# A change to a kernel

A Trainium2 kernel in raw Bass. Each change is traced through the code before it is run; then its result is given, and at the end why.

## The inputs

From the reference program:

~~~python
kernel_name = 'mk_decoder_postln_d1_seqx_r8_1b9ce9'
~~~

The reference program's inputs, by name, type and shape:

~~~text
x: float32 [32, 64, 512]
ctx_4096: float32 [32, 64, 512]
mask_BxSxS2_ff1: float32 [32, 64, 64]
L0_attn_Wq: float32 [512, 512]
L0_attn_bq: float32 [512]
L0_attn_Wk: float32 [512, 512]
L0_attn_bk: float32 [512]
L0_attn_Wv: float32 [512, 512]
L0_attn_bv: float32 [512]
L0_attn_Wo: float32 [512, 512]
L0_attn_bo: float32 [512]
L0_xattn_wq: float32 [512, 4096]
L0_xattn_wk: float32 [512, 1024]
L0_xattn_wv: float32 [512, 1024]
L0_xattn_wo: float32 [4096, 512]
L0_ffn_gate_w: float32 [16, 512]
L0_ffn_bias: float32 [16]
L0_ffn_Wg: float32 [16, 256, 512]
L0_ffn_Wu: float32 [16, 256, 512]
L0_ffn_Wd: float32 [16, 512, 256]
L0_ffn_Sg: float32 [256, 512]
L0_ffn_Su: float32 [256, 512]
L0_ffn_Sd: float32 [512, 256]
~~~

## The kernel

This version passes the check below. Parts that the changes do not touch are left out, as marked.

~~~python
import concourse.bass as bass
from concourse import mybir
from contextlib import ExitStack
F32, F16, BF16, U32 = mybir.dt.float32, mybir.dt.float16, mybir.dt.bfloat16, mybir.dt.uint32
ALU, ACT, AX = mybir.AluOpType, mybir.ActivationFunctionType, mybir.AxisListType
B, S, D = 32, 64, 512
T = B * S
P = 128
NT = T // P
TQ = 4
NQ = NT // TQ
QT = TQ * P
# ... lines 13 to 17 left out
NE, TOPK, FI = 16, 4, 256
IB = FI // P
ST = P
PICKS = T * TOPK
NTILES = 80
assert NTILES >= (PICKS + NE * (ST - 1)) // ST
COLS = NTILES + 4
RING = 4
DUMMY = 5
EW = KD * 2 * FI + IB * D
# ... lines 28 to 42 left out
    def mark(self, instruction, name, step, also=()):
# ... lines 44 to 62 left out
def events(per_step, extra=(), steps=NQ):
    out = []
    for q in range(steps):
        for name in per_step:
            out.append((q, name))
# ... lines 68 to 71 left out
def build(nc, x, xT, cT, maskf, wqT, wkT, wvT, b3, woT, bo, xwq, xwk, xwv, xwo,
# ... lines 73 to 75 left out
    with top:
# ... lines 77 to 80 left out
        bank = [top.enter_context(nc.psum_tensor(f"bank{n}", [P, 512], F32)) for n in range(8)]
# ... lines 82 to 84 left out
        ident = sb("ident", [P, P])
# ... lines 86 to 101 left out
        def split_on_pool(pool, chain, raw, hi, lo, scale=None):
            if scale:
                chain(pool.tensor_scalar(raw, raw, scale, None, ALU.mult))
            chain(pool.tensor_copy(hi, raw))
            chain(pool.tensor_tensor(lo, raw, hi, ALU.subtract))
        def chained(eng, s):
            n = [0]
            def chain(m):
                n[0] += 1
                m.then_inc(s, 1)
                eng.wait_ge(s, n[0])
            return chain
        def layernorm(tag, last, prefetch=None, prepare=None):
            with ExitStack() as ctx:
# ... lines 116 to 127 left out
                def _(dve):
# ... lines 129 to 137 left out
                    with dve.Fori(0, NQ) as i:
# ... lines 139 to 146 left out
                        for j in range(TQ if not last else 0):
                            dve.wait_ge(AC.sem, AC.value(f"hi{j}", r))
                            tok = bass.ds(i * QT + j * P, P)
                            DV.mark(dve.tensor_tensor(xl[:, :, tok], bank[j][:, :].rearrange("p (k t) -> p k t", k=KD),
                                                      xh[:, :, tok], ALU.subtract), f"lo{j}", r)
# ... lines 152 to 185 left out
                def _(pe):
# ... lines 187 to 189 left out
                    with pe.Fori(0, NQ) as i:
                        r = Step(i, 0)
                        for j in range(TQ):
                            pe.wait_ge(DV.sem, DV.value(f"norm{j}", r))
                            pe.wait_ge(DV.sem, before(DV, f"lo{j}", r))
                            for k in range(KD):
                                mm = pe.transpose(bank[j][:, k * P:(k + 1) * P], xn[j][:, k * P:(k + 1) * P], ident[:, :])
                            PE.mark(mm, f"turn{j}", r)
        class NormSteps:
# ... lines 199 to 212 left out
            def root(self, act, c, n):
                rows = slice(c * TQ, (c + n) * TQ)
                self.wait(act, self.DV, f"ag{c + n - 1}")
                self.AC.mark(act.activation(rstd[:, rows, :], mv[:, rows, 1:2], ACT.Sqrt, bias=eps[:, :]), f"sq{c}", self.now)
            def inverse(self, dve, c, n):
                rows = slice(c * TQ, (c + n) * TQ)
# ... lines 219 to 223 left out
            def guess(self, dve, c):
                rows = slice(c * TQ, c * TQ + TQ)
# ... lines 226 to 230 left out
            def inverse_root(self, pool, c):
                rows = slice(c * TQ, c * TQ + TQ)
# ... lines 233 to 246 left out
            def norm(self, act, c, timeline, event):
                self.wait(act, timeline, event)
                for t in range(c * TQ, c * TQ + TQ):
                    self.AC.mark(act.activation(acc[:, t, :], acc[:, t, :], ACT.Identity, bias=shift[:, t, 0:1], scale=rstd[:, t, 0:1]),
                                 f"no{c}.{t % TQ}", self.now)
            def rows_on_pool(self, pool, c, t, rows_h, rows_l):
                row = acc[:, c * TQ + t, :]
                self.wait(pool, self.AC, f"no{c}.{t}")
                self.PO.mark(pool.tensor_copy(rows_h[:, t, :], row), f"hi{c}.{t}", self.now)
                self.wait(pool, self.PO, f"hi{c}.{t}")
                self.PO.mark(pool.tensor_tensor(rows_l[:, t, :], row, rows_h[:, t, :], ALU.subtract), f"lo{c}.{t}", self.now)
            def turn_whole(self, pe, c, t, b):
                self.wait(pe, self.AC, f"no{c}.{t}")
                for k in range(KD):
                    mm = pe.transpose(b[:, k * P:(k + 1) * P], acc[:, c * TQ + t, k * P:(k + 1) * P], ident[:, :])
                self.PE.mark(mm, f"tu{c}.{t}", self.now)
            def high(self, act, c, t, b):
                tok = slice((c * TQ + t) * P, (c * TQ + t + 1) * P)
                self.wait(act, self.PE, f"tu{c}.{t}")
                self.AC.mark(act.activation(xh[:, :, tok], b[:, :].rearrange("p (k t) -> p k t", k=KD), ACT.Copy), f"hi{c}.{t}", self.now)
            def low(self, dve, c, t, b):
                tok = slice((c * TQ + t) * P, (c * TQ + t + 1) * P)
                self.wait(dve, self.AC, f"hi{c}.{t}")
                self.DV.mark(dve.tensor_tensor(xl[:, :, tok], b[:, :].rearrange("p (k t) -> p k t", k=KD), xh[:, :, tok], ALU.subtract),
                             f"lo{c}.{t}", self.now)
            def turn(self, pe, c, t, b, rows_h, rows_l):
                o = b[:, :].bitcast(F16)
                self.wait(pe, self.PO, f"lo{c}.{t}")
                for part, rows in enumerate((rows_h, rows_l)):
                    for k in range(KD):
                        col = (part * KD + k) * P
                        mm = pe.transpose(o[:, col:col + P], rows[:, t, k * P:(k + 1) * P], identh[:, :])
                self.PE.mark(mm, f"tu{c}.{t}", self.now)
            def turned(self, act, c, t, b):
                tok = slice((c * TQ + t) * P, (c * TQ + t + 1) * P)
                self.wait(act, self.PE, f"tu{c}.{t}")
                self.AC.mark(act.activation(xhl[:, :, :, tok], b[:, :].bitcast(F16).rearrange("p (a k t) -> p a k t", a=2, k=KD),
                                            ACT.Copy), f"cp{c}.{t}", self.now)
        def numbered(name, c, ts=range(TQ)):
            return [f"{name}{c}.{t}" for t in ts]
        def three_pass(pe, out_ap, pairs, start=True, stop=True):
            n = len(pairs)
            for m, (ah, al, bh, bl) in enumerate(pairs):
                pe.matmul(out_ap, ah, bh, start=start and m == 0, stop=False)
                pe.matmul(out_ap, ah, bl, start=False, stop=False)
                mm = pe.matmul(out_ap, al, bh, start=False, stop=stop and m == n - 1)
            return mm
        def self_attention(prefetch_ctx, next_front, next_out, ln):
            NG, FW = H1 // HG, 3 * P
            VW = HD1 + 1
            with ExitStack() as ctx:
                def b(name, shape, dt=F32):
                    return sb("sa_" + name, shape, dt, ctx)
                raw_f, wf_h, wf_l = (blocks(z, KD)(FW) for z in (raw_front, front_h, front_l))
                flat_f = [z[:, 0:KD * FW] for z in (raw_front, front_h, front_l)]
                raw_o, wo_h, wo_l = raw_out[:, 0:D], out_h[:, 0:D], out_l[:, 0:D]
# ... lines 303 to 309 stand in the diff
                mx, rs = b("mx", [P, 4, 8]), b("rs", [P, 2, 16, 1])
                vh, vl = b("vh", [P, TQ, P], F16), b("vl", [P, TQ, P], F16)
                vbh, vbl = (b(n, [P, 2, TQ, 4, 2, VW], F16) for n in ("vbh", "vbl"))
                pth, ptl = b("pth", [P, 4, TQ, P], F16), b("ptl", [P, 4, TQ, P], F16)
                at = b("at", [P, TQ, P])
                oh, ol = b("oh", [P, QT], F16), b("ol", [P, QT], F16)
                rows_h, rows_l = b("rows_h", [P, TQ, D], F16), b("rows_l", [P, TQ, D], F16)
                lower, upper = slice(0, KD * FW), slice(KD * FW, FRONT)
                s_rf, s_ro, s_cn, s_rb = sem("sa_s_rf"), sem("sa_s_ro"), sem("sa_s_cn"), sem("sa_s_rb")
                s_q0h, s_q0l, s_xq = (sem("sa_" + n) for n in ("s_q0h", "s_q0l", "s_xq"))
                s_st = [sem(f"sa_first{h}") for h in range(2)]
                s_acc = [sem(f"sa_rows{n}") for n in range(NQ)]
                s_pre_a, s_pre_v, s_zero, s_mask, s_bias = (sem("sa_" + n) for n in ("pre_a", "pre_v", "zero", "mask", "s_bias"))
                SB, PTB, PVB = [bank[2], bank[3]], [bank[4], bank[5]], [bank[6], bank[7]]
                home = {"k": bank[0], "q": bank[1], "v": bank[0], "oT": bank[1],
                        "w0": bank[0], "w1": bank[1], "w2": bank[6], "w3": bank[7]}
                J4 = range(4)
                PE = Timeline(sem("sa_pe"), events(["k", "pt0", "pt1", "q", "pt2", "pt3", "s0", "s1", "pv0", "pv1", "v", "oT",
                                                    "s2", "s3", "w0", "w1", "w2", "w3"]), NG,
                              ["pt0", "pt1", "pt2", "pt3", "pv0", "pv1", "oT", "w0", "w1", "w2", "w3"])
                AC = Timeline(sem("sa_act"), events(["kh", "pe0", "pe1", "ke", "qh", "ko", "pe2", "pe3", "ex0", "ex1", "vh", "oh",
                                                     "vb", "ex2", "ex3"], [(3, "oh", ["wfh"]), (0, "ex3", ["woh"])]), NG,
                              ["pe0", "pe1", "pe2", "pe3", "oh"])
                DV = Timeline(sem("sa_dve"), events(["kl", "pl0", "pl1", "ql", "pl2", "pl3", "mx0", "sb0", "mx1", "sb1",
                                                     "rc0", "no0", "rc1", "no1", "vl", "ol", "w0", "mx2", "w1", "sb2", "mx3", "sb3",
                                                     "w2", "w3"], [(3, "ol", ["wfl"]), (0, "w3", ["wol"])]), NG,
                              ["pl0", "pl1", "pl2", "pl3", "rc0", "no0", "rc1", "no1", "ol", "w0", "w1", "w2", "w3"])
                PO = Timeline(sem("sa_pool"), events(["vb"]), NG)
                freed = {"k": ("w0", 1), "q": ("w1", 1), "v": ("kl", 0)}
                block = ctx.enter_context(nc.Block())
                def gbank(pe, name, st):
                    event, back = freed[name]
                    pe.wait_ge(DV.sem, DV.value(event, st, back))
                    return home[name]
                def pair_block(out, v, e, b2):
                    return (out[64 * e:64 * e + 64, b2, :, :, e, 0:HD1],
                            v[64 * b2:64 * b2 + 64, :, :].rearrange("p t (j e d) -> p t j e d", j=4, e=2)[:, :, :, e, :])
                def turned_in(st, j):
                    return SB[j - 2] if st.i is None and j >= 2 else PTB[j % 2]
                def group_bias(n, i):
                    return bias[:, n, bass.ds(i, 1)]
                def back_group(st, i):
                    return NG - 1 if st.i is None else (i + NG - 1) % NG if st.q == 0 else i
                @block.sync
                def _(sp):
                    def front_weights(g):
                        for n, w in enumerate((wkT, wqT, wvT)):
                            sp.dma_start(raw_f[:, :, n * P:(n + 1) * P],
                                         w.rearrange("(k p) n -> p k n", p=P)[:, :, bass.ds(g * P, P)]).then_inc(s_rf, 16)
                    for h in range(2):
                        sp.dma_start(stage[0][:, 2 * h:2 * h + 2, :],
                                     xT.rearrange("(k p) t -> p k t", p=P)[:, 2 * h:2 * h + 2, 0:QT]).then_inc(s_st[h], 16)
                    front_weights(0)
                    sp.dma_start(ident[:, :], eye).then_inc(s_cn, 16)
                    sp.dma_start(caus[:, :], causal).then_inc(s_cn, 16)
                    sp.dma_start(par[:, :], parity).then_inc(s_cn, 16)
                    sp.dma_start(rawb[:, :, :], b3).then_inc(s_rb, 16)
                    sp.dma_start(raw_o, woT[0:P, :]).then_inc(s_ro, 16)
                    sp.wait_ge(s_pre_v, 1)
                    with sp.Fori(0, NG - 1) as i:
                        front_weights(i + 1)
                        sp.wait_ge(DV.sem, DV.value("wol", Step(i, 0)))
                        met(sp)
                        sp.dma_start(raw_o, woT[bass.ds((i + 1) * P, P), :]).then_inc(s_ro, 16)
                        sp.wait_ge(DV.sem, DV.value("wfl", Step(i, 3)))
                        met(sp)
                    next_front(sp, s_rf)
                    sp.wait_ge(DV.sem, DV.value("wol", Step(NG - 1, 0)))
                    next_out(sp)
                    sp.wait_ge(s_ro, 16 * NG)
                def split_front_hi(act):
                    return act.activation(flat_f[1], flat_f[0], ACT.Copy, scale=WS)
                def split_front_lo(dve):
                    return dve.scalar_tensor_tensor(flat_f[2], flat_f[0], WS, flat_f[1], ALU.mult, ALU.subtract)
                @block.gpsimd
                def _(pool):
                    chain = chained(pool, sem("sa_pool_chain"))
                    s_stage = [sem(f"sa_stage{n}") for n in range(2)]
                    s_a = [sem(f"sa_acc{n}") for n in range(NQ)]
                    views = [(xT, xh, xl), (cT, ch, cl)]
                    def load(n):
                        src = views[n // NQ][0].rearrange("(k p) t -> p k t", p=P)
                        q = n % NQ
                        pool.dma_start(stage[n % 2][:, :, :], src[:, :, q * QT:(q + 1) * QT]).then_inc(s_stage[n % 2], 16)
                    def split(n):
                        _, hi, lo = views[n // NQ]
                        tok = slice((n % NQ) * QT, (n % NQ + 1) * QT)
                        pool.wait_ge(s_stage[n % 2], 16 * ((n + 1) // 2))
                        for k in range(KD):
                            chain(pool.tensor_copy(hi[:, k, tok], stage[n % 2][:, k, :]))
                            chain(pool.tensor_tensor(lo[:, k, tok], stage[n % 2][:, k, :], hi[:, k, tok], ALU.subtract))
                        pool.sem_inc(s_xq, 1)
                    def rows_in(n):
                        rows = x.rearrange("(t p) d -> p t d", p=P)[:, n * TQ:(n + 1) * TQ, :]
                        pool.dma_start(acc[:, n * TQ:(n + 1) * TQ, :], rows).then_inc(s_a[n], 16)
                    def add_bias(n):
                        pool.wait_ge(s_a[n], 16)
                        pool.dma_start(acc[:, n * TQ:(n + 1) * TQ, :], bo.rearrange("(a b n) -> a b n", a=1, b=1).to_broadcast([P, TQ, D]),
                                       accum_op=ALU.add).then_inc(s_acc[n], 16)
                    pool.memset(eps[:, :], EPS)
                    for z in (vbh, vbl, wo_h, wo_l):
                        i_ = pool.memset(z[:], 0.0)
                    chain(i_)
                    for e in range(2):
                        i_ = pool.memset(vbh[64 * e:64 * e + 64, :, :, :, e, HD1:VW], 1.0)
                    chain(i_)
                    pool.sem_inc(s_zero, 1)
                    PO.start(pool)
                    pool.wait_ge(s_rf, 48)
# ... lines 419 to 425 stand in the diff
                    add_bias(NQ - 1)
                    split(1)
                    pool.wait_ge(s_q0l, 2)
                    load(2)
                    load(3)
                    add_bias(0)
                    rows_in(1)
                    rows_in(2)
                    split(2)
                    load(4)
                    for step in range(NG * NQ):
                        st = Step(step // NQ, step % NQ)
                        pool.wait_ge(DV.sem, DV.value("vl", st))
                        pool.wait_ge(PE.sem, PE.value("pv1", st))
                        for e in range(2):
                            for b2 in range(2):
                                low = pool.tensor_copy(*pair_block(vbl, vl, e, b2))
                                if (e, b2) != (1, 1):
                                    chain(low)
                        PO.mark(low, "vb", st)
                        pool.wait_ge(PO.sem, PO.value("vb", st))
                        if step == 0:
                            add_bias(1)
                            add_bias(2)
                        n = step + 3
                        if n < 2 * NQ:
                            split(n)
                            if n + 2 < 2 * NQ:
                                load(n + 2)
                        if n == 2 * NQ:
                            prefetch_ctx(pool)
                            pool.memset(out_h[:, D:], 0.0)
                            pool.memset(out_l[:, D:], 0.0)
                        if st.i == NG - 1 and st.q == 0:
                            pool.wait_ge(s_rf, 48 * (NG + 1))
                            split_on_pool(pool, chain, raw_front[:, upper], front_h[:, upper], front_l[:, upper], WS)
                        if st.i == NG - 1 and st.q == 2:
                            ln.inverse_root(pool, 0)
                            for t in range(TQ):
                                ln.rows_on_pool(pool, 0, t, rows_h, rows_l)
                @block.scalar
                def _(act):
                    for h in range(2):
                        act.wait_ge(s_st[h], 16)
                        act.activation(xh[:, 2 * h:2 * h + 2, 0:QT], stage[0][:, 2 * h:2 * h + 2, :], ACT.Copy).then_inc(s_q0h, 1)
                    act.wait_ge(s_rf, 48)
                    split_front_hi(act).then_inc(s_pre_a, 1)
                    AC.start(act)
                    act.wait_ge(s_pre_v, 1)
                    act.wait_ge(s_bias, 1)
                    act.wait_ge(s_cn, 48)
                    act.wait_ge(s_zero, 2)
                    def back_p(st, js):
                        for j in js:
                            act.wait_ge(PE.sem, PE.value(f"pt{j}", st))
                            act.wait_ge(PE.sem, PE.value("pv1", st, 1))
                            AC.mark(act.activation(pth[:, j, :, :].rearrange("p a b -> p (a b)"), turned_in(st, j)[:, :], ACT.Copy),
# ... lines 483 to 488 left out
                    def exponentials(st, js):
                        for j in js:
# ... lines 491 to 493 left out
                    def keys_of(st, e):
                        act.wait_ge(DV.sem, DV.value("kl", st))
                        act.wait_ge(PE.sem, PE.value("s3", st, 1))
                        AC.mark(act.activation(kx[:, e, :, :], kk[:, :, :], ACT.Copy, scale=par[:, e:e + 1]), ("ke", "ko")[e], st)
                    def step(i, q, last=False):
# ... lines 499 to 506 left out
                        AC.mark(act.activation(qh[:, :], home["q"][:, :], ACT.Identity, bias=group_bias(1, i)), "qh", st)
# ... lines 508 to 520 left out
                        for e in range(2):
                            for b2 in range(2):
                                dst, src = pair_block(vbh, vh, e, b2)
# ... lines 524 to 548 left out
                def _(dve):
                    dve.memset(sc[:], 1.0).then_inc(s_zero, 1)
                    for h in range(2):
                        k2 = slice(2 * h, 2 * h + 2)
# ... lines 553 to 566 left out
                    def back_norm(st, h):
# ... lines 568 to 572 left out
                        DV.mark(dve.tensor_tensor(at[:, 2 * h:2 * h + 2, :].rearrange("p t (g d) -> p (t g) d", d=HD1), sums[:, :, 0:HD1],
                                                  rs[:, h, :, :].to_broadcast([P, 16, HD1]), ALU.mult), f"no{h}", st)
# ... lines 575 to 584 left out
                    def most(st, j):
                        dve.wait_ge(PE.sem, PE.value(f"s{j}", st))
                        DV.mark(dve.tensor_reduce(mx[:, j, :], SB[j % 2][:, :].rearrange("p (a c) -> p a c", c=S), AX.X, ALU.max),
                                f"mx{j}", st)
                    def below_most(st, j):
                        dve.wait_ge(DV.sem, DV.value(f"mx{j}", st))
                        DV.mark(dve.tensor_tensor(sc[:, j, :, :, :].rearrange("p a b c -> p (a b) c"),
                                                  SB[j % 2][:, :].rearrange("p (a c) -> p a c", c=S),
                                                  mx[:, j, :].rearrange("p (a c) -> p a c", c=1).to_broadcast([P, 8, S]),
                                                  ALU.subtract), f"sb{j}", st)
                    def step(i, q, last=False):
# ... lines 596 to 605 left out
                        dve.wait_ge(AC.sem, AC.value("qh", st))
                        DV.mark(dve.scalar_tensor_tensor(ql[:, :], home["q"][:, :], group_bias(1, i), qh[:, :], ALU.add,
                                                         ALU.subtract), "ql", st)
# ... lines 609 to 660 left out
                    for t in range(TQ):
                        back_add(done, t)
                @block.tensor
                def _(pe):
                    PE.start(pe)
                    pe.wait_ge(s_q0l, 2)
                    pe.wait_ge(s_zero, 2)
                    pe.wait_ge(s_cn, 48)
                    pe.wait_ge(s_pre_v, 1)
                    def feature_major(name, st, col):
                        o = gbank(pe, name, st)
                        tok = slice(st.q * QT, (st.q + 1) * QT)
                        PE.mark(three_pass(pe, o[:, :], [(wf_h[:, k, col:col + P], wf_l[:, k, col:col + P], xh[:, k, tok],
                                                          xl[:, k, tok]) for k in range(KD)]), name, st)
                    def back_p(st, js):
                        for j in js:
                            pe.wait_ge(AC.sem, AC.value(f"ex{j}", st, 1))
                            if j < 2:
                                pe.wait_ge(DV.sem, DV.value(f"pl{j + 2}", st, 1))
                            elif st.i is None:
                                pe.wait_ge(DV.sem, DV.value(f"sb{j}", st, 1))
                            else:
                                pe.wait_ge(DV.sem, DV.value(f"pl{j - 2}", st))
                            for t in range(TQ):
                                mm = pe.transpose(turned_in(st, j)[:, t * P:(t + 1) * P],
                                                  sc[:, j, t, :, :].rearrange("p e k -> p (e k)"), ident[:, :])
                            PE.mark(mm, f"pt{j}", st)
                    def back_pv(st, h):
                        if h == 0:
                            pe.wait_ge(AC.sem, AC.value("vb", st, 1))
                            pe.wait_ge(PO.sem, PO.value("vb", Step(NG - 1, 0) if st.i is None else st, -3 if st.i is None else 1))
                            pe.wait_ge(DV.sem, DV.value("pl3", st))
                        for t in (2 * h, 2 * h + 1):
                            for b2 in range(2):
                                qs = slice(64 * b2, 64 * b2 + 64)
                                for j in J4:
                                    pair, c = "p e d -> p (e d)", (4 * (t % 2) + j) * 2 * VW
                                    mm = three_pass(pe, PVB[h][qs, c:c + 2 * VW],
                                                    [(pth[:, j, t, qs], ptl[:, j, t, qs], vbh[:, b2, t, j, :, :].rearrange(pair),
                                                      vbl[:, b2, t, j, :, :].rearrange(pair))])
                        PE.mark(mm, f"pv{h}", st)
                    def back_turn(st):
                        o = home["oT"]
                        pe.wait_ge(DV.sem, DV.value("no1", st))
                        for t in range(TQ):
                            mm = pe.transpose(o[:, t * P:(t + 1) * P], at[:, t, :], ident[:, :])
                        PE.mark(mm, "oT", st)
                    def back_out(st):
                        pe.wait_ge(DV.sem, DV.value("ol", st))
                        for t in range(TQ):
                            o = home[f"w{t}"]
                            tok = slice(t * P, (t + 1) * P)
                            PE.mark(three_pass(pe, o[:, :], [(oh[:, tok], ol[:, tok], wo_h, wo_l)]), f"w{t}", st)
                    def scores(st, js):
                        for j in js:
                            if j < 2:
# ... lines 717 to 731 stand in the diff
                        if q:
                            pe.wait_ge(s_xq, q)
                        def values(ts):
                            for t in ts:
                                tok = slice(q * QT + t * P, q * QT + (t + 1) * P)
                                mm = three_pass(pe, home["v"][:, t * P:(t + 1) * P],
                                                [(xh[:, k, tok], xl[:, k, tok], wf_h[:, k, 2 * P:3 * P], wf_l[:, k, 2 * P:3 * P])
                                                 for k in range(KD)])
                            return mm
                        feature_major("k", st, 0)
                        back_p(st, (0, 1))
                        feature_major("q", st, P)
                        back_p(st, (2, 3))
                        gbank(pe, "v", st)
                        values((0, 1, 2))
                        pe.wait_ge(AC.sem, AC.value("ko", st))
                        pe.wait_ge(DV.sem, DV.value("ql", st))
                        if q == 0:
                            pe.wait_ge(s_mask, 1)
                        scores(st, (0, 1))
                        back_pv(st, 0)
                        back_pv(st, 1)
                        PE.mark(values((3,)), "v", st)
                        back_turn(st)
                        scores(st, (2, 3))
                        back_out(st)
                    with pe.Fori(0, NG - 1) as i:
                        for q in range(NQ):
                            step(i, q)
                    for q in range(NQ):
                        step(NG - 1, q, True)
                    done = Step(None, 0)
                    back_p(done, (0, 1))
                    for t in range(2):
                        pe.wait_ge(DV.sem, DV.value(f"w{t}", done, 1))
                        ln.turn(pe, 0, t, home[f"w{t}"], rows_h, rows_l)
                    back_p(done, (2, 3))
                    back_pv(done, 0)
                    back_pv(done, 1)
                    for t in range(2):
                        ln.turn(pe, 0, 2 + t, PTB[t], rows_h, rows_l)
                    ln.wait(pe, ln.AC, "cp0.1")
                    back_turn(done)
                    back_out(done)
        def cross_attention(cs, sn, s_cn, s_ro, ln):
            NG = HKV
            FW = GQ * HD2 + 2 * HD2
            with ExitStack() as ctx:
                def b(name, shape, dt=F32):
                    return sb("xa_" + name, shape, dt, ctx)
                raw_f, wf_h, wf_l = (blocks(z, KD)(FW) for z in (raw_front, front_h, front_l))
                flat_f = [z[:, 0:KD * FW] for z in (raw_front, front_h, front_l)]
                raw_o, wo_h, wo_l = (blocks(z, GQ)(D) for z in (raw_out, out_h, out_l))
                NR = 1 + GQ
                x0 = [b(f"x0_{r}", [P, QT]) for r in range(3)]
                xs = [b(f"xs_{r}", [P, QT]) for r in range(3)]
# ... lines 788 to 791 left out
                rkh, rkl = b("rkh", [P, 2 * TQ, S], F16), b("rkl", [P, 2 * TQ, S], F16)
                rqh, rql = (b(n, [P, GQ // 2, 2 * TQ, 2, S], F16) for n in ("rqh", "rql"))
                sc = b("sc", [P, 2, TQ, 2, S])
# ... lines 795 to 799 left out
                SB, PTB, PVB = [bank[2], bank[3]], [bank[4], bank[5]], [bank[6], bank[7], bank[4], bank[5]]
# ... lines 801 to 819 left out
                def heads(o, tp, b2):
                    return o[:, :, :].rearrange("p h (t b s) -> p t b h s", t=TQ, b=2)[:, 2 * tp:2 * tp + 2, b2, :, :]
# ... lines 822 to 828 left out
                def _(sp):
# ... lines 830 to 843 left out
                    def store_chunk(i, q):
                        for half, buffer in enumerate((chunk_h, chunk_l)):
                            c = half * EW + (q % 2) * CH
# ... lines 847 to 869 left out
                def _(pool):
                    pool.wait_ge(s_cn, 32)
                    PO.start(pool)
                    def step(i, q, first=False):
                        st = Step(i, q)
                        for r in range(NR):
                            pool.wait_ge(AC.sem, AC.value(f"r{r}", st))
                            xr = xs[r % 3][:, :].rearrange("p (a s) -> p a s", s=S)
                            PO.mark(pool.tensor_tensor(xr, xr, sn[:, :].rearrange("p (a s) -> p a s", a=1)
                                                       .to_broadcast([P, QT // S, S]), ALU.mult), f"sm{r}", st)
                        pool.wait_ge(DV.sem, DV.value("rc", st))
                        s4 = sc[:, :, :, :, :].rearrange("p h t b k -> p (h t b) k")
                        PO.mark(pool.tensor_tensor(s4, s4, rs[:, :, :].rearrange("p h (t a) -> p (h t) a", a=1)
                                                   .to_broadcast([P, 16, S]), ALU.mult), "nm", st)
# ... lines 884 to 889 left out
                def _(act):
# ... lines 891 to 897 left out
                    def back_o(st, cs_):
                        for c in cs_:
                            tp, b2 = c // 2, c % 2
                            act.wait_ge(PE.sem, PE.value(f"pv{c}", st))
                            act.wait_ge(PE.sem, PE.value("w3", st, 1))
                            AC.mark(act.activation(heads(oh, tp, b2), PVB[c][:, :].rearrange("p (t h s) -> p t h s", t=2, h=GQ),
# ... lines 904 to 911 left out
                    def rotated_hi(st, r, also=()):
# ... lines 913 to 915 left out
                        AC.mark(act.activation(rotated(rkh, rqh, r), rr[r % 2][:, :].rearrange("p (a s) -> p a s", s=S),
# ... lines 917 to 972 left out
                def _(dve):
# ... lines 974 to 981 left out
                    def back_lo(st, cs_):
                        for c in cs_:
                            tp, b2 = c // 2, c % 2
                            dve.wait_ge(AC.sem, AC.value(f"hi{c}", st))
                            DV.mark(dve.tensor_tensor(heads(ol, tp, b2), PVB[c][:, :].rearrange("p (t h s) -> p t h s", t=2, h=GQ),
                                                      heads(oh, tp, b2), ALU.subtract), f"lo{c}", st)
# ... lines 988 to 993 left out
                    def cosine(st, r, also=()):
                        dve.wait_ge(AC.sem, AC.value(f"r{r}", st))
                        xr = x0[r % 3][:, :].rearrange("p (a s) -> p a s", s=S)
                        DV.mark(dve.tensor_tensor(xr, home[f"r{r}"][:, :].rearrange("p (a s) -> p a s", s=S), cs[:, :].rearrange("p (a s) -> p a s", a=1)
                                                  .to_broadcast([P, QT // S, S]), ALU.mult), f"cm{r}", st, also)
# ... lines 999 to 1003 left out
                    def rotated_lo(st, r, also=()):
                        dve.wait_ge(AC.sem, AC.value(f"h{r}", st))
                        DV.mark(dve.tensor_tensor(rotated(rkl, rql, r), rr[r % 2][:, :].rearrange("p (a s) -> p a s", s=S),
                                                  rotated(rkh, rqh, r), ALU.subtract), f"l{r}", st, also)
                    def smax(st, h, part, also=()):
                        s3 = sc[:, h, :, :, :].rearrange("p a b c -> p (a b) c")
                        if part == "mn":
                            bnd = bound[:, 2 * TQ * st.q:2 * TQ * (st.q + 1), :]
                            dve.wait_ge(PE.sem, PE.value(f"s{h}", st))
                            DV.mark(dve.tensor_tensor(s3, SB[h][:, :].rearrange("p (a c) -> p a c", a=8), bnd, ALU.min),
# ... lines 1014 to 1017 left out
                        else:
                            dve.wait_ge(DV.sem, DV.value(f"mx{h}", st))
                            DV.mark(dve.tensor_tensor(s3, s3, mx[:, h, :].rearrange("p (a c) -> p a c", c=1)
                                                      .to_broadcast([P, 8, S]), ALU.subtract), f"sb{h}", st, also)
# ... lines 1022 to 1100 left out
                def _(pe):
                    PE.start(pe)
                    def back_p(st):
                        pe.wait_ge(PO.sem, PO.value("nm", st, 1))
                        for h in range(2):
                            pe.wait_ge(DV.sem, DV.value(f"lo{2 + h}", st, 1))
                            for t in range(TQ):
                                mm = pe.transpose(PTB[h][:, t * P:(t + 1) * P],
                                                  sc[:, h, t, :, :].rearrange("p b k -> p (b k)"), ident[:, :])
                            PE.mark(mm, f"pt{h}", st)
                    def back_pv(st):
                        pe.wait_ge(DV.sem, DV.value("pl1", st))
                        pe.wait_ge(DV.sem, DV.value("vl", st, 1))
                        for c in range(4):
                            tp, b2 = c // 2, c % 2
                            if c < 2:
                                pe.wait_ge(DV.sem, DV.value(f"lo{c}", st, 1))
                            rows = slice(64 * b2, 64 * b2 + 64)
                            for t2 in range(2):
                                t = 2 * tp + t2
                                mm = three_pass(pe, PVB[c][:, t2 * 256:(t2 + 1) * 256],
                                                [(vh[rows, t, :], vl[rows, t, :], pth[rows, :, t, :], ptl[rows, :, t, :])])
                            PE.mark(mm, f"pv{c}", st)
                    def back_out(st, ts=range(TQ)):
                        if st.q == 1:
                            pe.wait_ge(DV.sem, DV.value("wol", st))
                        for t in ts:
# ... lines 1128 to 1130 left out
                            tok = slice(t * P, (t + 1) * P)
                            PE.mark(three_pass(pe, o[:, :], [(oh[:, h, tok], ol[:, h, tok], wo_h[:, h, :], wo_l[:, h, :])
                                                             for h in range(GQ)]), f"w{t}", st)
                    def scores(st, h, also=()):
                        pe.wait_ge(DV.sem, DV.value("cm4" if h == 0 else "vl", st))
                        pe.wait_ge(DV.sem, DV.value(f"l{2 * h + 2}", st))
                        for bb in range(2 * TQ):
                            pair = "p a s -> p (a s)"
                            mm = three_pass(pe, SB[h][:, 64 * bb:64 * bb + 64],
                                            [(rqh[:, h, bb, :, :].rearrange(pair), rql[:, h, bb, :, :].rearrange(pair),
                                              rkh[:, bb, :], rkl[:, bb, :])])
                        PE.mark(mm, f"s{h}", st, also)
                    def step(i, q, first=False):
# ... lines 1144 to 1146 left out
                        tok = slice(q * QT, (q + 1) * QT)
# ... lines 1148 to 1151 left out
                        for r in range(NR):
# ... lines 1153 to 1159 left out
                            PE.mark(three_pass(pe, o[:, :], [(wf_h[:, k, c:c + P], wf_l[:, k, c:c + P], ah[:, k, tok],
                                                              al[:, k, tok]) for k in range(KD)]), f"r{r}", st, skipped.get(r, ()))
# ... lines 1162 to 1165 left out
                        for t in range(TQ):
                            tk = slice(q * QT + t * P, q * QT + (t + 1) * P)
                            mm = three_pass(pe, o[:, t * P:(t + 1) * P],
                                            [(ch[:, k, tk], cl[:, k, tk], wf_h[:, k, c:c + P], wf_l[:, k, c:c + P])
                                             for k in range(KD)])
                        PE.mark(mm, "v", st, ("w0", "w1") if alone else ())
# ... lines 1172 to 1193 left out
        def shared_weights(m):
            s_w, s_c, s_ch = sem("se_w"), sem("se_c"), sem("se_chain")
            def prefetch(sp):
# ... lines 1197 to 1199 left out
                sp.dma_start(m.bias[:, :], gbias.rearrange("(a n) -> a n", a=1).to_broadcast([P, NE])).then_inc(s_c, 16)
# ... lines 1201 to 1205 left out
            def prepare(pool):
                chain = chained(pool, s_ch)
                pool.wait_ge(s_w, 32)
                for raw, hi, lo, n in ((raw_front, front_h, front_l, KD * 2 * FI), (raw_out, out_h, out_l, IB * D)):
                    split_on_pool(pool, chain, raw[:, 0:n], hi[:, 0:n], lo[:, 0:n], WS)
# ... lines 1211 to 1214 left out
            def b(name, shape, dt=F32):
                return sb("moe_" + name, shape, dt, where)
# ... lines 1217 to 1235 left out
        def turn_rows(pe, m, slot, high, low):
            for part, o in enumerate((high, low)):
                for k in range(KD):
                    mm = pe.matmul(o[:, k * P:(k + 1) * P], m.rows[:, slot, part * D + k * P:part * D + (k + 1) * P], identh[:, :],
                                   start=True, stop=True)
            return mm
        def route_and_shared(m):
            with ExitStack() as ctx:
                def b(name, shape, dt=F32):
                    return sb("ro_" + name, shape, dt, ctx)
# ... lines 1246 to 1308 left out
                def _(pool):
# ... lines 1310 to 1322 left out
                    def tile_numbers(*groups):
                        for g in groups:
                            wait(pool, DV, f"col{g}")
                            no = m.tile_no[:, g * NR:(g + 1) * NR].rearrange("p (n a) -> p n a", a=1).to_broadcast([P, NR, COLS])
# ... lines 1327 to 1384 left out
                def _(dve):
# ... lines 1386 to 1399 left out
                    def one_hot(out, values, g):
                        shape = [P, NR, out.shape[2]]
                        v = values[:, :, :].rearrange("p j t -> p (j t)")[:, g * NR:(g + 1) * NR]
                        return dve.tensor_tensor(out[:, :, :], io[:, 0:shape[2]].rearrange("p (a c) -> p a c", a=1).to_broadcast(shape),
                                                 v.rearrange("p (n a) -> p n a", a=1).to_broadcast(shape), ALU.is_equal)
# ... lines 1405 to 1423 left out
                    then(dve.tensor_tensor(sg[:, :, :], sg[:, :, :], bi[:, :].rearrange("p (a e) -> p a e", a=1)
                                           .to_broadcast(tall), ALU.add))
# ... lines 1426 to 1433 left out
                    for j in range(TOPK):
                        i = dve.tensor_tensor(pick[:, j, :, :], io[:, 0:NE].rearrange("p (a e) -> p a e", a=1).to_broadcast(tall),
                                              idf[:, :, j:j + 1].to_broadcast(tall), ALU.is_equal)
# ... lines 1437 to 1442 left out
                    dve.scalar_tensor_tensor(m.w4[:, :, :], top8[:, :, 0:TOPK], 1 / (WS * OS),
                                             rt[:, :].rearrange("p (t a) -> p t a", a=1).to_broadcast([P, NT, TOPK]),
# ... lines 1445 to 1449 left out
                    ex = before[:, NT, :].rearrange("p (e a) -> p e a", a=1).to_broadcast([P, NE, T // ST])
                    then(dve.tensor_tensor(more[:, :, :], ex, lim[:, :].rearrange("p (a k) -> p a k", a=1)
                                           .to_broadcast([P, NE, T // ST]), ALU.is_gt))
                    then(dve.tensor_reduce(till[:, :], more[:, :, :], AX.X, ALU.add))
                    then(dve.tensor_tensor(prior[:, :, :], bel[:, :, :], till[:, :].rearrange("p (a e) -> p a e", a=1)
                                           .to_broadcast([P, NE, NE]), ALU.mult))
# ... lines 1456 to 1459 left out
                    dve.tensor_tensor(past[:, :, :], io[0:1, 0:NTILES + 2].rearrange("p (n a) -> p n a", a=1).to_broadcast(wide),
                                      end[0:1, :].rearrange("p (a e) -> p a e", a=1).to_broadcast(wide), ALU.is_ge)
                    then(dve.tensor_tensor(sg[:, :, :], before[:, 0:NT, :], start[:, :].rearrange("p (a e) -> p a e", a=1)
                                           .to_broadcast(tall), ALU.add))
# ... lines 1464 to 1510 left out
                def _(pe):
                    def place_picks(*groups):
                        for g in groups:
# ... lines 1514 to 1516 left out
                            for n in range(NR):
                                pe.matmul(bank[0][:, 0:COLS], at_row[g % 2][:, n, :], tile_at[g % 2][:, n, :],
                                          start=g == 0 and n == 0, stop=False)
                                mm = pe.matmul(bank[0][:, 0:COLS], at_row[g % 2][:, n, :], part_at[g % 2][:, n, :],
                                               start=False, stop=g == PLACES - 1 and n == NR - 1)
                            PE.mark(mm, f"place{g}", N0)
                    def front(q, blocks_of=range(IB)):
                        tok = slice(q * QT, (q + 1) * QT)
                        for n in blocks_of:
                            if q:
                                wait(pe, DV, f"z{q - 1}.{n}")
                            for u in range(2):
                                c = u * FI + n * P
                                mm = three_pass(pe, bank[2 + 2 * n + u][:, :],
                                                [(wf_h[:, k, c:c + P], wf_l[:, k, c:c + P], xh[:, k, tok], xl[:, k, tok])
                                                 for k in range(KD)])
                            PE.mark(mm, f"gu{q}.{n}", N0)
                    def back(q):
                        wait(pe, PO, f"zl{q}.1")
                        for t in range(TQ):
# ... lines 1537 to 1542 left out
                            tok = slice(t * P, (t + 1) * P)
                            PE.mark(three_pass(pe, bank[6 + t % 2][:, :], [(zh[:, n, tok], zl[:, n, tok], wo_h[:, n, :], wo_l[:, n, :])
                                                                           for n in range(IB)]), f"y{q}.{t}", N0)
                    wait(pe, DV, "split")
                    for t in range(NT):
                        tok = slice(t * P, (t + 1) * P)
                        mm = three_pass(pe, bank[0][:, t * NE:(t + 1) * NE],
                                        [(xh[:, k, tok], xl[:, k, tok], gh[:, k, :], gl[:, k, :]) for k in range(KD)])
                    PE.mark(mm, "logits", N0)
# ... lines 1552 to 1573 left out
        def experts(m):
            U = 4
            NR = NTILES // U
            with ExitStack() as ctx:
                def b(name, shape, dt=F32):
                    return sb("mo_" + name, shape, dt, ctx)
# ... lines 1580 to 1585 left out
                XH, XL, GU, ZT, Y = bank[0], bank[1], [bank[2], bank[3]], [bank[4], bank[5]], [bank[6], bank[7]]
# ... lines 1587 to 1685 left out
                def _(pe):
# ... lines 1687 to 1704 left out
                    def turn_z(st):
                        par = st.q % 2
                        pe.wait_ge(DV.sem, DV.value("z", st))
                        for n in range(IB):
                            mm = pe.transpose(ZT[par][:, n * P:(n + 1) * P], z[par][:, n * P:(n + 1) * P], ident[:, :])
                        PE.mark(mm, "zt", st)
# ... lines 1711 to 1840 left out
        with ExitStack() as held:
            ch, cl = sb("ch", [P, KD, T], F16, held), sb("cl", [P, KD, T], F16, held)
            bound = sb("bound", [P, B, S], F32, held)
            def mask_bound(pool):
                s_m, chain = sem("mask_in"), chained(pool, sem("mask_chain"))
# ... lines 1846 to 1849 left out
                chain(pool.tensor_scalar(bd, bd, 0.0, 0.0, ALU.is_equal, ALU.is_equal))
                chain(pool.tensor_scalar(bd, bd, BIG, -1e9 * float(HD2) ** 0.5, ALU.mult, ALU.add))
            cs, sn = sb("cs", [P, S], F32, held), sb("sn", [P, S], F32, held)
# ... lines 1853 to 1878 left out
def kernel(**inputs):
# ... lines 1880 to 1884 left out
    half = HD2 // 2
    inv = (np.float32(1.0) / np.power(np.float32(10000.0), np.arange(0, HD2, 2, dtype=np.float32) / np.float32(HD2))).astype(np.float32)
    ang = (np.arange(S, dtype=np.float32)[None, :] * inv[:, None]).astype(np.float32)
    cos, sin = np.cos(ang) / np.float32(WS), np.sin(ang) / np.float32(WS)
    pos = np.arange(P) % S
    arrays = {
# ... lines 1891 to 1905 left out
        "causal": np.where(np.arange(S)[None, :] <= pos[:, None], np.float32(0.0), np.float32(-1e30)).astype(np.float32),
# ... lines 1907 to 1921 left out
    for name, a in arrays.items():
        a = np.ascontiguousarray(a)
        given[f"in_{name}"] = a
        args.append(nc.dram_tensor(f"in_{name}", a.shape, mybir.dt.from_np(a.dtype), kind="ExternalInput").ap())
    args.append(nc.dram_tensor("scratch_x", (T, 2 * D), F16, kind="Internal").ap())
    args.append(nc.dram_tensor("scratch_y", (PICKS + (COLS + DUMMY) * P, D), F32, kind="Internal").ap())
    args.append(nc.dram_tensor("scratch_w", (NE * P, 2 * EW), F16, kind="Internal").ap())
# ... lines 1929 to 1931 left out
    return r.results[0]["out_0"].reshape(B, S, D)
~~~

## The check

Each version is built for the chip and then run in the instruction-level simulator with its race detector on. The run must end, and the outputs must be finite and agree with the reference within bounds. A version can fail by a data race, a semaphore race, a deadlock, NaN or inf, wrong values, a read of memory that it has not written, or a refusal by the build. The simulator fills memory that was never written with NaN and refuses most reads of bytes that still belong to an earlier tile. The race detector takes semaphore waits and drains, with what follows from them, as order. Queue order serves between TensorE's matmuls and transposes, except in the row-tile case below; on another engine it does not order a compute instruction's write after an earlier compute instruction's read, whatever the distance. It also counts as data races, when nothing orders them, two engines on one PSUM bank and 32-partition quadrant, reads included; two matmuls from different row tiles of one tiling mode into one bank and quadrant; and two Pool instructions in which different Q7 cores both read or both write the same 16 partitions, the cores being counted from each operand's start partition. A wait on an engine's compute instruction covers its earlier compute instructions. Most reads of SBUF or PSUM bytes last written under another tensor's name are refused, padding included.

## Change 1, to the kernel above

~~~diff
--- before.py
+++ after.py
@@ -303,7 +303,7 @@
                 stage = [b(f"stage{n}", [P, KD, QT]) for n in range(2)]
                 rawb, bias = b("rawb", [P, 3, NG]), b("bias", [P, 3, NG])
                 par, caus = b("par", [P, 2]), b("caus", [P, S])
-                maskb, identb = b("maskb", [P, 8, S], BF16), b("identb", [P, P], BF16)
+                maskb, identb = b("maskb", [P, 8, S], BF16), b("identb", [P, 2, S], BF16)
                 qh, ql = b("qh", [P, QT], F16), b("ql", [P, QT], F16)
                 kk, kx = b("kk", [P, 2, QT], F16), b("kx", [P, 2, 2, QT], F16)
                 sc = b("sc", [P, 4, TQ, 2, S])
@@ -419,7 +419,9 @@
                     load(1)
                     rows_in(NQ - 1)
                     pool.wait_ge(s_cn, 48)
-                    pool.tensor_copy(identb[:, :], ident[:, :])
+                    for h in range(2):
+                        half = slice(64 * h, 64 * h + 64)
+                        chain(pool.tensor_copy(identb[half, :, :], ident[half, half].rearrange("p (a c) -> p a c", a=1).to_broadcast([64, 2, S])))
                     pool.tensor_copy(identh[:, :], ident[:, :])
                     pool.tensor_copy(maskb[:, :, :], caus[:, :].rearrange("p (a c) -> p a c", a=1).to_broadcast([P, 8, S])).then_inc(s_mask, 1)
                     rows_in(0)
@@ -717,15 +719,20 @@
                                 pe.wait_ge(DV.sem, DV.value(f"sb{j + 2}", st, 1))
                             else:
                                 pe.wait_ge(DV.sem, DV.value(f"sb{j - 2}", st))
-                            r = slice(32 * j, 32 * j + 32)
-                            pe.matmul(SB[j % 2][:, :], identb[:, :], maskb[:, :, :].rearrange("p a c -> p (a c)"), start=True, stop=False,
-                                      skip_group_check=True)
-                            for t in range(TQ):
+                        for j in js:
+                            half = slice(64 * (j % 2), 64 * (j % 2) + 64)
+                            pe.matmul(SB[j % 2][:, :], identb[half, :, :].rearrange("p a c -> p (a c)"),
+                                      maskb[half, :, :].rearrange("p a c -> p (a c)"), start=True, stop=False, skip_group_check=True)
+                        for t in range(TQ):
+                            for n in range(3):
                                 for b2 in range(2):
-                                    tok, o = slice(t * P + b2 * 64, t * P + b2 * 64 + 64), SB[j % 2][64 * b2:64 * b2 + 64, t * P:(t + 1) * P]
-                                    pe.matmul(o, qh[r, tok], kx[r, :, 0, tok], start=False, stop=False, skip_group_check=True)
-                                    pe.matmul(o, qh[r, tok], kx[r, :, 1, tok], start=False, stop=False, skip_group_check=True)
-                                    mm = pe.matmul(o, ql[r, tok], kx[r, :, 0, tok], start=False, stop=True, skip_group_check=True)
+                                    ends = []
+                                    for j in js:
+                                        r = slice(32 * j, 32 * j + 32)
+                                        tok, o = slice(t * P + b2 * 64, t * P + b2 * 64 + 64), SB[j % 2][64 * b2:64 * b2 + 64, t * P:(t + 1) * P]
+                                        ends.append(pe.matmul(o, (qh, qh, ql)[n][r, tok], kx[r, :, (0, 1, 0)[n], tok],
+                                                              start=False, stop=n == 2, skip_group_check=True))
+                        for j, mm in zip(js, ends):
                             PE.mark(mm, f"s{j}", st)
                     def step(i, q, last=False):
                         st = Step(i, q)
~~~

### Trace

1. The diff, hunk by hunk.
 - Allocation: `identb` goes from `[P, P]` BF16 to `[P, 2, S]` BF16. With P = 128 and S = 64 both are 256 bytes per partition.
 - Pool setup: one copy of `ident` becomes two 64-partition copies, each passed through `chain`, on semaphore `sa_pool_chain`. The copies into `identh` and `maskb` stay.
 - `scores`: the waits for both members of `js` now come first. Then come two mask matmuls with K = 64, into `SB[0]` (bank 2) and `SB[1]` (bank 3). The score matmuls are reordered to t, n, b2, j, and the two marks come after the loops.

2. Contents of `identb`. For h = 0, `ident[0:64, 0:64]` is an identity of 64, viewed as [64, 1, 64] and broadcast to [64, 2, 64]. For h = 1, `ident[64:128, 64:128]` is the other diagonal block, also an identity. Every partition p therefore holds a one at columns p%64 and 64 + p%64. The destination `identb[half, :, :]` has shape [64, 2, 64], which matches. Both operands are SBUF, legal for Pool, and start at partitions 0 and 64. Both halves are written under the name `identb` before any read in the printed code.

3. Does the new mask product give the old values? The output is out[m, n] = sum over k in the half of `identb[k, m] * maskb[k, n]`, which is `maskb[64*(j%2) + m%64, n]`. `maskb` comes from `caus`, whose host array uses `pos = np.arange(P) % S`, so rows r and r+64 are equal. Row 70 needs the mask of position 6. With half 0 it reads row 6, and with half 1 it reads row 70, the same values. Products with zero are finite because -1e30 is finite. The values are unchanged.

4. Could the Pool copies race across Q7 cores? The first copy covers partitions 0-63 and the second 64-127, with cores counted from the start partition, so the same cores serve different partitions. `chain` does `then_inc(s, 1)` and then `eng.wait_ge(s, n[0])`, so each copy has completed before the next Pool instruction starts. The `identh` copy follows the second wait, and it and the `maskb` copy both start at partition 0. The preceding memsets end in `chain(i_)`. Two more increments only shift the local count `n[0]`, so each later chain wait still names its own total. That suspicion closes on the chain's wait.

5. Does TensorE read `identb` too early? `if q == 0: pe.wait_ge(s_mask, 1)` precedes the first `scores`. The increment sits on the `maskb` copy, and the Pool stream issues that copy only after the waits on both `identb` copies. `ident` itself is covered by `pool.wait_ge(s_cn, 48)`. No read precedes its writer.

6. Can moving the waits forward deadlock? For `js = (0, 1)` the waits are for `sb2` and `sb3` of the previous step. Those depend on `s2` and `s3` of that step, already issued. In addition, `back_p` has already waited for `ex3` of the previous step. For `js = (2, 3)` the waits are `sb0` and `sb1` of this step, which depend on `s0` and `s1`, issued earlier in `scores(st, (0, 1))`. On the DVE timeline `sb0, mx1, sb1` come before `w0` and `mx2`, so neither waits on `s2`. No cycle arises in the first, a middle or the last step.

7. Which matmul carries which mark? At t = 3, n = 2, b2 = 1, `ends` is rebuilt and holds the last matmul for each j, in js order. `zip(js, ends)` gives `s0` to j = 0's last and `s1` to j = 1's, in timeline order and in issue order. For a wait on `s0`, all earlier TensorE instructions are covered, and the only later one belongs to j = 1 in bank 3. DVE's `mx0` reads bank 2, so it does not collide with it. The Trainium skill's TensorE page states that matmuls start and end in program order, row packing included, so `s1`'s increment does not overtake `s0`'s. The body of `mark` is left out; the printed calls pass an instruction object, as before.

8. Accumulation bits. Each mask matmul has `start=True` and writes 128 partitions by 512 columns of its own bank. By the PSUM page of the Trainium skill it clears that bank's bits over the written quadrants and sets them again. No later `start=True` touches the bank until the next group. For one output region the score products still run `qh*kx0`, `qh*kx1`, `ql*kx0`, added onto the mask in the same order. Rounding is unchanged.

9. Row tiles among the score matmuls. For `js = (0, 1)`, j = 0 uses rows 0-31 into bank 2 and j = 1 uses rows 32-63 into bank 3. For `js = (2, 3)`, rows 64-95 go to bank 2 and rows 96-127 to bank 3. The interleaved pairs have different row tiles and different banks. Within one j, b2 selects partitions 0-63 or 64-127 from the same row tile. Between j = 0 and j = 2 in bank 2 stands the `sb0` wait, with `sb1` likewise for bank 3.

10. Row tiles between masks and scores. The masks sit at rows 0-63 (bank 2) and 64-127 (bank 3), so the two masks do not meet. For j = 1 the mask uses rows 64-127 and the scores use rows 32-63, both into bank 3. For j = 2 the mask uses rows 0-63 and the scores rows 64-95, both into bank 2. Is that the forbidden pairing? The masks are 64-row tiles with 128 columns, and the scores are 32-row tiles with 64 columns, so the tiling modes differ. The conflict is stated for row tiles of one tiling mode. Queue order then has to carry the accumulation, and the phrase "except across row tiles" leaves some doubt. The two modes are never mixed as equal-sized tiles in one bank, so the conflict as worded is not met.

11. Operand legality. The K = 64 stationary is [64, 128] BF16, contiguous after the rearrange; the moving operand is [64, 512] BF16; the output is one fp32 bank. Start partitions 0 and 64 are tile boundaries. Use of `qh`, `ql` and `kx` still ends before `s3`, on which `keys_of` waits for reuse.

12. Weighing: values, waits, marks and Pool ordering all close. The riskiest new access is j = 1's mask from rows 64-127 followed by scores from rows 32-63 in bank 3. It closes on the differing tiling modes and TensorE queue order. The version is expected to pass, with a PSUM row-tile race as the leading alternative.

Verdict before the run: it passes the check (chance of passing: 80 in 100).

### Result

The version passed the check. It also gave the right result on a Trainium2 chip.

## Why change 1 passed

A near version failed with a data race:

~~~text
RaceCondition: Serialization hazard (Pool instruction with Q7 core 0 reading SBUF partitions 64-79 then Pool instruction with Q7 core 4 reading SBUF partitions 64-79): the earlier instruction is Pool instruction #15 and engine Pool is only synchronized with Pool instructions through #11 when the current instruction issues; two Q7 cores both reading, or both writing, the same 16 SBUF partitions at the same time can corrupt data and hang the Pool engine (seen on trn2 hardware). Make the Pool engine wait for the earlier instruction's completion before it issues the current one.
Earlier instruction:
[cut]
~~~

From that version to this one:

~~~diff
--- before.py
+++ after.py
@@ -422,5 +422,5 @@
                     for h in range(2):
                         half = slice(64 * h, 64 * h + 64)
-                        pool.tensor_copy(identb[half, :, :], ident[half, half].rearrange("p (a c) -> p a c", a=1).to_broadcast([64, 2, S]))
+                        chain(pool.tensor_copy(identb[half, :, :], ident[half, half].rearrange("p (a c) -> p a c", a=1).to_broadcast([64, 2, S])))
                     pool.tensor_copy(identh[:, :], ident[:, :])
                     pool.tensor_copy(maskb[:, :, :], caus[:, :].rearrange("p (a c) -> p a c", a=1).to_broadcast([P, 8, S])).then_inc(s_mask, 1)
~~~

The easiest place to break is the Pool setup. The single full copy of `ident` became two 64-partition copies. Q7 cores are counted from the operand's start partition, so the copy of `ident[64:128, 64:128]` has core 0 on partitions 64-79. The next instruction, `pool.tensor_copy(identh[:, :], ident[:, :])`, starts at 0 and has core 4 on those same partitions.

The Trainium skill's GPSIMD page says consecutive Pool instructions are no barrier between cores. The rule that decides the case comes from the message: two Q7 cores must not both read, or both write, the same 16 partitions at once.

The line that holds is `chain(pool.tensor_copy(identb[half, :, :], ...))`. It does `m.then_inc(s, 1)` and `eng.wait_ge(s, n[0])`, so the upper copy has completed before the `identh` copy issues.

The near version lacked `chain`. Its message names core 0 and then core 4, both reading 64-79. Instruction #15 is likely the upper `identb` copy, and the current one likely the `identh` copy. Only the second wait is needed against this pair: the lower copy puts cores 0-3 on 0-63, as the `identh` copy does. In the kernel before the change, both copies started at partition 0, so each partition kept its core.

The trace in hindsight. The cause was reached: step 4 decided it, with cores counted from the start partition and the `identh` copy placed after the second chain wait. It did not spell out the pair, core 0 then core 4 on partitions 64-79, and step 12 ranked a TensorE access as riskier than this one. Step 11 rests partly on left-out lines: the printed `keys_of` wait on `s3` guards `kx`, while the waits guarding `qh` and `ql` are not all printed. Step 7 leaves the body of `mark` unseen, and says so. The pass settles step 10's doubt for the checker: a 64-row mask followed by 32-row scores in bank 3 was not flagged. The separate chip run gave right results with that order.

To carry over. When a full-partition Pool operation is split into copies that start at different partitions, recount which Q7 core serves each 16 partitions in neighbouring Pool instructions, shared reads included, and find a completion wait wherever the core changes.
